# A change to a kernel

A Trainium2 kernel in raw Bass. Each change is traced through the code before it is run; then its result is given, and at the end why.

## The inputs

From the reference program:

~~~python
kernel_name = 'mk_xattn_seq_d1_seqx_r8_61e8bb'
~~~

The reference program's inputs, by name, type and shape:

~~~text
x: float32 [8, 256, 256]
ctx_2048: float32 [8, 1601, 256]
mask_BxS2_bf1: bool [8, 1601]
L0_xattn_ln1_w: float32 [256]
L0_xattn_ln1_b: float32 [256]
L0_xattn_q_w: float32 [256, 256]
L0_xattn_q_b: float32 [256]
L0_xattn_k_w: float32 [256, 256]
L0_xattn_k_b: float32 [256]
L0_xattn_v_w: float32 [256, 256]
L0_xattn_v_b: float32 [256]
L0_xattn_cproj_w: float32 [256, 256]
L0_xattn_cproj_b: float32 [256]
L0_xattn_ln2_w: float32 [256]
L0_xattn_ln2_b: float32 [256]
L0_xattn_fc_w: float32 [256, 1024]
L0_xattn_fc_b: float32 [1024]
L0_xattn_proj_w: float32 [1024, 256]
L0_xattn_proj_b: float32 [256]
~~~

## The kernel

This version passes the check below. Parts that the changes do not touch are left out, as marked.

~~~python
from contextlib import ExitStack
import numpy as np
import concourse.bass as bass
from concourse import mybir
F32 = mybir.dt.float32
F32R = mybir.dt.float32r
BF16 = mybir.dt.bfloat16
U8 = mybir.dt.uint8
I32 = mybir.dt.int32
ALU = mybir.AluOpType
ACT = mybir.ActivationFunctionType
AX = mybir.AxisListType
P = 128
B, LQ, LK, D = 8, 256, 1601, 256
H, HD = 16, 16
INNER = 4 * D
KC = D // P
TOK = B * LQ // P
QT = LQ // P
KT = -(-LK // P)
KP = KT * P
TAIL = LK - (KT - 1) * P
HG = 4
SLOTS = H // HG
HM = P // HD
VW = HD + 1
NT = [3, 3, 3, 4]
CH = len(NT)
T0 = [sum(NT[:c]) for c in range(CH)]
# ... lines 30 to 35 stand in the diff
MASKROW, MAXROW = 3 * HD, 3 * HD + 1
KROWS = MAXROW + 1
SCALE = 1.0 / float(np.sqrt(HD))
# ... lines 39 to 41 left out
TG = 512
NTG = B * LQ // TG
# ... lines 44 to 99 stand in the diff
def build(nc, x, ctx_t, mask, w_kv, w_qc, fc, pj, cols, rows, ident, out):
    stack = ExitStack()
    with stack:
        def sb(name, shape, dt, where=stack):
            return where.enter_context(nc.sbuf_tensor(name, shape, dt))
# ... lines 105 to 111 stand in the diff
        S = stack.enter_context(nc.psum_tensor("S", [P, 4, 512], F32))
        O = stack.enter_context(nc.psum_tensor("O", [P, 2, 512], F32))
        MB = stack.enter_context(nc.psum_tensor("MB", [P, 512], F32))
        XB = stack.enter_context(nc.psum_tensor("XB", [P, 512], F32))
        KB = O[:, 1, :]
# ... lines 117 to 126 left out
        rs1 = sb("rs1", [P, 4, TOK], F32)
# ... lines 128 to 131 left out
        mx = sb("mx", [P, 2, QT, BLK], F32R)
        mxp = sb("mxp", [P, QT, HG, 4], F32)
        mrow = sb("mrow", [P, 2, QT * BLK], F32)
        ot = sb("ot", [P, QBLK, BLK], F32)
# ... lines 136 to 142 stand in the diff
        bv_s, bc_s, pjb_s = (rows_s[:, i, :] for i in range(3))
        mid = ExitStack()
        kst = sb("kst", [P, SLOTS, NJ, KP], F32R, mid)
        qst = sb("qst", [P, SLOTS, NJ, LQ], F32R, mid)
        kst_d, qst_d = kst[:].bitcast(F32), qst[:].bitcast(F32)
        mid.close()
        last = ExitStack()
        g = sb("g", [P, 2, TG], F32, last)
        g_hi = sb("g_hi", [P, NI, TG], F32R, last)
        g_lo = sb("g_lo", [P, NI, TG], F32R, last)
# ... lines 153 to 159 stand in the diff
        mk_f = pr[0:B, 2:4, :].rearrange("p a n -> p (a n)")[:, 0:LK]
# ... lines 161 to 174 stand in the diff
        fc_hi = sb("fc_hi", [P, KC, INNER], F32R, late)
        fc_lo = sb("fc_lo", [P, KC, INNER], F32R, late)
# ... lines 177 to 187 left out
        v_out, q_out = sem("v_out"), sem("q_out")
        mask_out, some_out, some_in, ones_in, mlpw_in, xagain_in = map(
            sem, ("mask_out", "some_out", "some_in", "ones_in", "mlpw_in", "xagain_in"))
        pads_set, w_split, mask_steps = map(sem, ("pads_set", "w_split", "mask_steps"))
        hi_done, lo_done, kh_done, qh_done, ql_done = map(sem, ("hi_done", "lo_done", "kh_done", "qh_done", "ql_done"))
        ln_steps, ln_root = sem("ln_steps"), sem("ln_root")
# ... lines 194 to 197 left out
        kb_ready, kb_taken, mb_ready, mb_taken, xb_ready, xb_taken = map(
            sem, ("kb_ready", "kb_taken", "mb_ready", "mb_taken", "xb_ready", "xb_taken"))
# ... lines 200 to 229 left out
        first = section("first")
        whole = section("whole")
# ... lines 232 to 237 left out
        XA_VAR = 4 * QT + 1
        XB0 = XA_VAR + 5
        XB_VAR = XB0 + 2 * (TOK - 2 * QT) + 1
        def failed(eng):
            eng.wait_ge(flag_done, 1)
# ... lines 243 to 249 stand in the diff
            for g_ in halves:
                r0, h0 = g_ * HALF, HG * (s % 2) + NJ * g_
                eng.dma_start(kst_d[r0:r0 + 2 * HD, s, :, 0:LK], rows_of[:, h0:h0 + NJ, 0:LK]).then_inc(s_.slot_in[s], 16)
                eng.dma_start(kst_d[r0 + 2 * HD:r0 + 3 * HD, s, :, 0:LK], rows_of[0:HD, h0:h0 + NJ, 0:LK]
                              ).then_inc(s_.slot_in[s], 16)
# ... lines 255 to 268 left out
        def first_fill(eng, b, s, halves=range(2)):
            eng.wait_ge(q_out, 32 * (b + 1))
            k_landed(eng, UK * b + CH * (s // 2 + 1))
            if b == 0:
                eng.wait_ge(mask_out, 16)
                eng.wait_ge(ones_in, 16 * 6)
            else:
                eng.wait_ge(first.scores_done, STEPS * (b - 1) + KT * (s + 1))
            fill(eng, first, b, s, halves)
        @block.sync
        def _(sp):
            def store_k(b, mt, c):
                u, t, n = UK * b + CH * mt + c, T0[c] * P, NK[c]
                sp.wait_ge(kb_taken, k_use(b, mt, c) + 1)
                sp.dma_start(k_scr[b, mt, :, :, t:t + n].rearrange("r p t -> p r t"),
                             kpart[:, u % KBUF, :, 0:n].bitcast(F32)).then_inc(k_out[u % KBUF], 16)
# ... lines 285 to 294 left out
            def first_rows(b, s):
                sp.wait_ge(mrow_done, rows_use(b, s) + 1)
                send_rows(first, b, s)
            def constant_rows():
                for r0 in (0, HALF):
                    sp.dma_start(kst_d[r0 + MASKROW:r0 + MASKROW + 1, :, :, LK:KP].rearrange("p s j t -> p (s j) t"),
# ... lines 301 to 308 stand in the diff
            load_ctx(sp, 0, 1)
            load_ctx(sp, 0, 2)
            sp.dma_start(w_qc_s[:], w_qc).then_inc(wqc_in, 16)
            load_ctx(sp, 0, 3)
            sp.dma_start(hid[:, 2 * QT:TOK, :], x[2 * QT:TOK].rearrange("n p d -> p n d")).then_inc(xrest_in, 16)
# ... lines 314 to 326 left out
            first_rows(0, 0)
            first_rows(0, 1)
# ... lines 329 to 349 stand in the diff
                for t in range(TOK):
                    sp.wait_ge(s_.ob_done, t + 1)
                    sp.dma_start(out[t * P:(t + 1) * P, :], ob[:, t % 2, :]).then_inc(s_.out_done[t % 2], 16)
                for i in range(2):
                    sp.wait_ge(s_.out_done[i], 16 * TOK // 2)
            store_out(first)
            sp.wait_ge(v_out, 16 * B)
            with failed(sp):
                for s in range(SLOTS):
                    sp.sem_inc(whole.mrow_in[s], ONE)
                sp.wait_ge(pads_set, 11)
                constant_rows()
                sp.wait_ge(ones_in, 16 * 12)
                sp.dma_start(hid[:], x.rearrange("n p d -> p n d")).then_inc(xagain_in, 16)
                with sp.Fori(0, B) as b:
# ... lines 365 to 372 stand in the diff
                store_out(whole)
        @block.gpsimd
        def _(pool):
            nc.gpsimd.memset(ones[:], 1.0).then_inc(pads_set, 1)
# ... lines 377 to 399 stand in the diff
                rows_ = slice(QT * b, QT * b + QT)
                nc.gpsimd.tensor_tensor(hid[:, rows_, :], hid[:, rows_, :], bc_s.unsqueeze(1).broadcast_to([P, QT, D]),
                                        ALU.add).then_inc(xb_done, 1)
# ... lines 403 to 406 left out
            pool.wait_ge(rows_in, 16)
            x_bias(0)
# ... lines 409 to 415 stand in the diff
            pool.wait_ge(mlpw_in, 32)
# ... lines 417 to 437 left out
        def _(act):
            act.dma_start(mk_u, mask).then_inc(mask_in, 16)
            act.dma_start(cols_s[:], cols).then_inc(cols_in, 16)
            act.dma_start(rows_s[:], rows.partition_broadcast(P)).then_inc(rows_in, 16)
# ... lines 442 to 448 stand in the diff
            def h_root(s_, i, t0, t1):
                act.wait_ge(s_.var_done, i + 1)
                nc.scalar.activation(rs[:, 1, t0:t1], rs[:, 0, t0:t1], ACT.Sqrt).then_inc(s_.root_done, 1)
            def exponential(s_, b, n):
                act.wait_ge(s_.scores_done, STEPS * b + n + 1)
                nc.scalar.activation(pr[:, n % PBUF, :], S[:, 2 * (n % 2):2 * (n % 2) + 2, :]
                                     .rearrange("p a n -> p (a n)"), ACT.Exp).then_inc(s_.exp_done, 1)
            def y_t(s_, c):
                for k in range(KC):
                    act.wait_ge(s_.yt_ready, KC * c + k + 1)
# ... lines 459 to 462 left out
            def gelus(s_):
                for c in range(NTG):
# ... lines 465 to 473 left out
                    if c == 0 and s_ is first:
                        h_root(first, 1, HEAD, TOK)
            def next_ctx(b, c):
# ... lines 477 to 488 stand in the diff
            act.wait_ge(pads_set, 4)
            act.wait_ge(mask_in, 16)
            nc.scalar.activation(mk_f, mk_u, ACT.Copy).then_inc(mask_steps, 1)
# ... lines 492 to 498 left out
            first_fill(act, 0, 0, [1])
            first_fill(act, 0, 1)
# ... lines 501 to 519 stand in the diff
            gelus(first)
            with failed(act):
                with act.Fori(0, B) as b:
                    for n in range(STEPS):
                        exponential(whole, b, n)
                h_root(whole, 0, 0, TOK)
                y_t(whole, 0)
                gelus(whole)
        @block.vector
        def _(dve):
# ... lines 530 to 558 left out
            def x_stats(n):
                nc.vector.bn_stats(st[:, n, :], hid[:, n, :]).then_inc(ln_steps, 1)
# ... lines 561 to 566 left out
            def x_normalise(b):
                for q in range(QT):
                    n = QT * b + q
                    last = nc.vector.tensor_scalar(xn[:, q, :], hid[:, n, :], mv1[:, n, 0:1], rs1[:, 2, n:n + 1],
                                                   ALU.subtract, ALU.mult)
                last.then_inc(xn_done, 1)
            def k_evac(b, mt, c):
# ... lines 574 to 577 left out
                dve.wait_ge(kb_ready, use + 1)
                nc.vector.tensor_scalar(kpart[:, i, 0, 0:n], KB[:, 0:n], bk_s[:, mt:mt + 1], None, ALU.add
                                        ).then_inc(kh_done, 1)
                dve.wait_ge(kh_done, u + 1)
# ... lines 582 to 598 stand in the diff
                    last = nc.vector.tensor_scalar(xT[:, k, :], XB[:, k * LQ:(k + 1) * LQ], ln1_w[:, k:k + 1],
                                                   ln1_b[:, k:k + 1], ALU.mult, ALU.add)
                last.then_inc(xb_taken, 1)
            def q_evac(b, use):
                dve.wait_ge(some_in, 16)
                dve.wait_ge(xb_ready, use + 1)
# ... lines 605 to 615 left out
            def max_evac(b, s, j, kb, mb):
# ... lines 617 to 628 stand in the diff
                    dve.wait_ge(mb_taken, mb + 1)
                    dve.wait_ge(kb_taken, kb + 1)
# ... lines 631 to 638 left out
            def take_o(b, s):
                n = SLOTS * b + s
                if n > 0:
                    dve.wait_ge(good_steps, n + 1)
                    dve.wait_ge(first.att_filled, n)
                dve.wait_ge(first.o_ready, n + 1)
                turn_o().then_inc(first.o_taken, 1)
# ... lines 646 to 656 left out
            def divide(b, s):
                n = SLOTS * b + s
                dve.wait_ge(first.o_taken, n + 1)
                if n >= 2:
                    dve.wait_ge(first.att_done, n // 2)
                quotient(first, n, s)
                if s % 2 == 1:
                    dve.wait_ge(first.att_filled, n + 1)
                    turn_att(s).then_inc(first.att_done, 1)
# ... lines 666 to 670 left out
            def hidden(b, use):
                rows_ = slice(QT * b, QT * b + QT)
                dve.wait_ge(xb_done, b + 1)
                dve.wait_ge(xb_ready, use + 1)
                nc.vector.tensor_tensor(hid[:, rows_, :], XB[:, :].rearrange("p (q d) -> p q d", q=QT), hid[:, rows_, :],
                                        ALU.add).then_inc(xb_taken, 1)
                dve.wait_ge(xb_taken, use + 1)
                h_stats(first, b)
# ... lines 679 to 683 left out
            def rs_rows(r, t0, t1):
                return [r[:, i, t0:t1] for i in range(4)]
# ... lines 686 to 714 left out
            def mlp(s_):
                for c in range(NTG):
# ... lines 717 to 733 left out
                    for t in range(TT):
# ... lines 735 to 738 left out
                        nc.vector.tensor_tensor(ob[:, n % 2, :], O[:, n % 2, 0:D], pjb_s, ALU.add).then_inc(s_.ob_half, 1)
# ... lines 740 to 747 stand in the diff
            nc.vector.memset(mx[:].bitcast(F32), 0.0).then_inc(mx_zeroed, 1)
            nc.vector.memset(att[:], 0.0).then_inc(att_zeroed, 1)
            dve.wait_ge(x_in, 16)
            for n in range(2 * QT):
                x_stats(n)
            x_moments(0, 2 * QT, 2 * QT)
# ... lines 754 to 832 stand in the diff
                    for i, (q, k, w) in enumerate(ALLKEYS):
# ... lines 834 to 869 left out
        def _(pe):
            def product3(dst, w, m):
                terms = [(a, c) for (wh, wl), (mh, ml) in zip(w, m) for a, c in ((wh, mh), (wh, ml), (wl, mh))]
                for i, (a, c) in enumerate(terms):
                    last = nc.tensor.matmul(dst, a, c, start=i == 0, stop=i == len(terms) - 1)
                return last
            def bank_free(taken, uses):
                if uses > 0:
                    pe.wait_ge(taken, uses)
            def k_unit(b, mt, c):
                n, cut = NKE[c], slice(mt * P, (mt + 1) * P)
                if mt == 0:
# ... lines 882 to 895 stand in the diff
                for k in range(KC):
                    for q in range(QT):
                        last = nc.tensor.transpose(XB[:, k * LQ + q * P:k * LQ + (q + 1) * P],
                                                   xn[:, q, k * P:(k + 1) * P], idn[:])
                last.then_inc(xb_ready, 1)
            def q_unit(use):
                bank_free(xb_taken, use)
                for mt in range(2):
                    for k in range(KC):
                        last = nc.tensor.matmul(XB[:, mt * LQ:(mt + 1) * LQ], w_qc_s[:, 0, k, mt * P:(mt + 1) * P],
                                                xT[:, k, :], start=k == 0, stop=k == KC - 1)
                last.then_inc(xb_ready, 1)
# ... lines 908 to 921 left out
            def score_products(s, kt, n):
                for j in range(NJ):
                    for g_ in range(2):
                        rows_ = slice(g_ * HALF, g_ * HALF + KROWS)
                        last = nc.tensor.matmul(S[:, 2 * (n % 2) + g_, j * LQ:(j + 1) * LQ],
                                                kst[rows_, s, j, kt * P:(kt + 1) * P], qst[rows_, s, j, :],
                                                start=True, stop=True)
# ... lines 929 to 935 stand in the diff
            def scores(b, n):
                s, kt = divmod(n, KT)
                if kt == 0:
                    pe.wait_ge(first.mrow_in[s], ROWS_IN * (b + 1))
                if STEPS * b + n >= 2:
                    pe.wait_ge(first.exp_done, STEPS * b + n - 1)
                score_products(s, kt, n).then_inc(first.scores_done, 1)
# ... lines 943 to 949 stand in the diff
                last = value_products(b % 2, s, kt, n)
                if kt == KT - 1:
                    last.then_inc(first.o_ready, 1)
            def cproj_products():
                for q in range(QT):
                    for k in range(KC):
                        last = nc.tensor.matmul(XB[:, q * D:(q + 1) * D], attT[:, k, q * P:(q + 1) * P],
                                                w_qc_s[:, 1, k, :], start=k == 0, stop=k == KC - 1)
                return last
            def cproj(b, use):
                pe.wait_ge(first.att_done, SLOTS // 2 * (b + 1))
                bank_free(xb_taken, use)
                cproj_products().then_inc(xb_ready, 1)
# ... lines 963 to 979 left out
            def mlp(s_):
                for c in range(NTG):
# ... lines 982 to 997 left out
                    for t in range(TT):
# ... lines 999 to 1004 left out
                        for i in range(NI):
# ... lines 1006 to 1008 left out
                            for m, (w, v) in enumerate(((g_hi, pj_hi), (g_hi, pj_lo), (g_lo, pj_hi))):
                                last = nc.tensor.matmul(O[:, n % 2, 0:D], w[:, i, cut], v[:, i, :],
                                                        start=i == 0 and m == 0, stop=i == NI - 1 and m == 2)
                        last.then_inc(s_.pj_ready, 1)
            pe.sem_inc(whole.exp_done, ONE)
# ... lines 1014 to 1075 stand in the diff
                pe.wait_ge(whole.slot_in[s], 16 * (FILLS + 1) * (b + 1))
                for h in range(HG):
# ... lines 1078 to 1083 left out
            with failed(pe):
                pe.wait_ge(again_zeroed, 1)
                with pe.Fori(0, B) as b:
                    for s in range(SLOTS):
                        all_maxima(SLOTS * b + s, b, s)
                        pe.wait_ge(whole.mrow_in[s], ONE + ROWS_IN * (b + 1))
                        for kt in range(KT):
                            n = KT * s + kt
                            pe.wait_ge(whole.exp_done, STEPS * b + n + ONE)
                            score_products(s, kt, n).then_inc(whole.scores_done, 1)
                            pe.wait_ge(whole.exp_done, STEPS * b + n + 1 + ONE)
                            if kt == 0:
                                pe.wait_ge(whole.o_taken, ONE + SLOTS * b + s)
                            last = value_products(0, s, kt, n)
                        last.then_inc(whole.o_ready, 1)
                    pe.wait_ge(whole.att_done, ONE + SLOTS // 2 * b + SLOTS // 2)
                    pe.wait_ge(x_taken, ONE + b)
                    cproj_products().then_inc(x_ready, 1)
# ... lines 1102 to 1138 left out
~~~

## The check

Each version is built for the chip and then run in the instruction-level simulator with its race detector on. The run must end, and the outputs must be finite and agree with the reference within bounds. A version can fail by a data race, a semaphore race, a deadlock, NaN or inf, wrong values, a read of memory that it has not written, or a refusal by the build. The simulator fills memory that was never written with NaN and refuses most reads of bytes that still belong to an earlier tile. The race detector takes semaphore waits and drains, with what follows from them, as order. Queue order serves between TensorE's matmuls and transposes, except in the row-tile case below; on another engine it does not order a compute instruction's write after an earlier compute instruction's read, whatever the distance. It also counts as data races, when nothing orders them, two engines on one PSUM bank and 32-partition quadrant, reads included; two matmuls from different row tiles of one tiling mode into one bank and quadrant; and two Pool instructions in which different Q7 cores both read or both write the same 16 partitions, the cores being counted from each operand's start partition. A wait on an engine's compute instruction covers its earlier compute instructions. Most reads of SBUF or PSUM bytes last written under another tensor's name are refused, padding included.

## Change 1, to the kernel above

~~~diff
--- before.py
+++ after.py
@@ -30,6 +30,7 @@
 NK = [min(LK, (T0[c] + NT[c]) * P) - T0[c] * P for c in range(CH)]
 NKE = [n + n % 2 for n in NK]
 NKM = max(NKE)
+CTX = LK + LK % 2
 CHUNK = [c for c in range(CH) for _ in range(NT[c])]
 HALF = P // 2
 NJ = HG // 2
@@ -44,56 +45,51 @@
 TT = TG // P
 NI = INNER // P
 QG = HG * LQ
-PBUF = 4
+PBUF = 6
 STEPS = SLOTS * KT
-PAIRS = STEPS // 2
+QUADS = STEPS // 4
 SAMPLE = 256
 KBUF = 4
 CTX_AT = [24, 28, 32, 36]
-K_AT = {0: (0, 0), 2: (0, 1), 4: (0, 2), 6: (0, 3), 8: (1, 0), 10: (1, 1), 12: (1, 2), 14: (1, 3)}
-V_AT = {0: 0, 1: 1, 6: 2, 7: 3, 9: 4, 11: 5, 12: 6, 13: 7, 15: 8, 16: 9, 18: 10, 20: 11, 22: 12}
-MAX_AT = {3: (0, 2, 0), 5: (0, 2, 1), 9: (0, 3, 0), 11: (0, 3, 1),
-          15: (1, 0, 0), 17: (1, 0, 1), 21: (1, 1, 0), 23: (1, 1, 1)}
-DIV_AT = {1: SLOTS - 1, 8: 0, 14: 1, 21: 2}
-CPROJ_AT, XT_AT, Q_AT = 3, 4, 5
-XSUMS_AT = {6 + i: 2 * QT + i for i in range(TOK - 2 * QT)}
-YN_AT, YT_AT = 13, 16
-STRADDLE = (7, 20)
+K_AT = {0: (0, 0), 1: (0, 1), 3: (0, 2), 4: (0, 3), 5: (1, 0), 7: (1, 1), 8: (1, 2), 10: (1, 3)}
+V_AT = {0: 0, 5: 1, 6: 2, 9: 3, 10: 4, 11: 5, 12: 6}
+MAX_AT = {1: (0, 2, 0), 2: (0, 2, 1), 5: (0, 3, 0), 6: (0, 3, 1),
+          8: (1, 0, 0), 9: (1, 0, 1), 11: (1, 1, 0), 12: (1, 1, 1)}
+CPROJ_AT, XT_AT, Q_AT = 1, 2, 3
+STRADDLE = {0: 2, 3: 3, 10: 1}
+XSUMS_AT = {3 + i: (2 * QT + 2 * i, 2 * QT + 2 * i + 1) for i in range(TOK // 2 - QT)}
+YN_AT, YT_AT = 8, 9
 BLK = 32
 QBLK = LQ // BLK
-HEAD_K = [(mt, c) for mt in range(2) for c in range(CH)]
-HEAD_MAX = [(s, j) for s in range(2) for j in range(NJ)]
+KV = -(-KT // 2)
+HEAD_K = ["k00", "k01", "k02", "k03", "k10", "k11", "k12", "k13", "m00", "m01", "m10", "m11"]
+HEAD_MAX = ["m00", "m01", "m10", "m11"]
+HEAD_X = ["v0", "xt", "q", "v1", "v2", "v3", "v4", "v5", "v6"]
 class Section:
     pass
-def kb_pairs(b):
-    return sorted([p for p in K_AT if b + 1 < B] + [p for p, (d, _, _) in MAX_AT.items() if b + d < B])
-def mb_pairs(b):
-    return sorted(p for p, (d, _, _) in MAX_AT.items() if b + d < B)
-def xb_pairs(b):
-    return sorted(([CPROJ_AT] if b > 0 else []) + ([XT_AT, Q_AT] + list(V_AT) if b + 1 < B else []))
-def uses_before(head, pairs, b, p):
-    return head + sum(len(pairs(i)) for i in range(b)) + sum(q < p for q in pairs(b))
-KB_HEAD = len(HEAD_K) + len(HEAD_MAX)
-MB_HEAD = len(HEAD_MAX)
-XB_HEAD = KT + 2
-def kb_use(b, p):
-    return uses_before(KB_HEAD, kb_pairs, b, p)
-def mb_use(b, p):
-    return uses_before(MB_HEAD, mb_pairs, b, p)
-def xb_use(b, p):
-    return uses_before(XB_HEAD, xb_pairs, b, p)
-def pair_of(table, what):
-    return [p for p, w in table.items() if w == what][0]
-XB_END = XB_HEAD + sum(len(xb_pairs(b)) for b in range(B))
-MB_END = MB_HEAD + sum(len(mb_pairs(b)) for b in range(B))
-KB_END = KB_HEAD + sum(len(kb_pairs(b)) for b in range(B))
-HEAD_X = ["v0", "v1", "v2", "xt", "q"] + [f"v{t}" for t in range(3, KT)]
+def max_quads(b):
+    return [j for j, (d, _, _) in MAX_AT.items() if b + d < B]
+def k_quads(b):
+    return list(K_AT) if b + 1 < B else []
+def x_quads(b):
+    return ([CPROJ_AT] if b > 0 else []) + ([XT_AT, Q_AT] + list(V_AT) if b + 1 < B else [])
+def uses_before(head, quads, b, j):
+    return head + sum(len(quads(i)) for i in range(b)) + sum(q < j for q in quads(b))
+def mb_use(b, j):
+    return uses_before(len(HEAD_MAX), max_quads, b, j)
+def xb_use(b, j):
+    return uses_before(len(HEAD_X), x_quads, b, j)
+def kb_use_max(b, j):
+    return uses_before(len(HEAD_K), max_quads, b, j) + uses_before(0, k_quads, b, j)
+def kb_use_k(b, j):
+    return uses_before(len(HEAD_K), max_quads, b, j + 1) + uses_before(0, k_quads, b, j)
+def quad_of(table, what):
+    return [j for j, w in table.items() if w == what][0]
+XB_END, MB_END, KB_END = xb_use(B, 0), mb_use(B, 0), kb_use_max(B, 0)
 def k_use(b, mt, c):
-    return HEAD_K.index((mt, c)) if b == 0 else kb_use(b - 1, pair_of(K_AT, (mt, c)))
-def v_use(b, kt):
-    return HEAD_X.index(f"v{kt}") if b == 0 else xb_use(b - 1, pair_of(V_AT, kt))
-def q_use(b):
-    return HEAD_X.index("q") if b == 0 else xb_use(b - 1, Q_AT)
+    return HEAD_K.index(f"k{mt}{c}") if b == 0 else kb_use_k(b - 1, quad_of(K_AT, (mt, c)))
+def v_use(b, i):
+    return HEAD_X.index(f"v{i}") if b == 0 else xb_use(b - 1, quad_of(V_AT, i))
 def rows_use(b, s):
     return SLOTS * b + s
 ALLKEYS = [(q, k, KP // 4) for q in range(QT) for k in range(0, KP, KP // 4)]
@@ -105,7 +101,7 @@
         def sem(name):
             return stack.enter_context(nc.semaphore(name))
         k_scr = nc.dram_tensor("k_scr", [B, 2, 2, P, KP], F32).ap()
-        v_scr = nc.dram_tensor("v_scr", [B, P, SLOTS, KT * HG * VW], F32).ap()
+        v_scr = nc.dram_tensor("v_scr", [B, P, KT, H * VW], F32).ap()
         q_scr = nc.dram_tensor("q_scr", [B, 2, 2, P, LQ], F32).ap()
         mask_scr = nc.dram_tensor("mask_scr", [B, LK], F32).ap()
         some_scr = nc.dram_tensor("some_scr", [1, B], F32).ap()
@@ -136,7 +132,7 @@
         rec = sb("rec", [P, QBLK], F32)
         att = sb("att", [P, QBLK, BLK], F32)
         attT = sb("attT", [P, KC, LQ], F32)
-        ones = sb("ones", [2, LQ], F32)
+        ones = sb("ones", [2, P], F32)
         some_b = sb("some_b", [B, 2], F32)
         ln1_w, ln1_b, ln2_w, ln2_b = (cols_s[:, 2 * i:2 * i + 2] for i in range(4))
         bq_s, bk_s, fcb_s = cols_s[:, 8:10], cols_s[:, 10:12], cols_s[:, 12:20]
@@ -153,7 +149,7 @@
         ob = sb("ob", [P, 2, D], F32, last)
         last.close()
         kst_room = sb("kst_room", [P, SLOTS * NJ * (KP + LQ)], F32)
-        vsl = sb("vsl", [P, 2, SLOTS, KT, HG * VW], F32)
+        vsl = sb("vsl", [P, 2, KT, H * VW], F32)
         pr = sb("pr", [P, PBUF, QG], F32)
         w_raw = pr[:, 0, :].rearrange("p (a k d) -> p a k d", a=2, k=KC)
         mk_u = pr[0:B, 1, :].bitcast(U8)[:, 0:LK]
@@ -161,14 +157,16 @@
         early = ExitStack()
         w_hi = sb("w_hi", [P, 2, KC, D], F32R, early)
         w_lo = sb("w_lo", [P, 2, KC, D], F32R, early)
-        c_hi = sb("c_hi", [P, CH, KC, NKM], F32R, early)
-        cT = sb("cT", [P, CH, KC, NKM], F32, early)
-        c_lo = sb("c_lo", [P, CH, KC, NKM], F32R, early)
+        c_hi = sb("c_hi", [P, KC, CTX], F32R, early)
+        cT = sb("cT", [P, KC, CTX], F32, early)
+        c_lo = sb("c_lo", [P, KC, CTX], F32R, early)
         kpart = sb("kpart", [P, KBUF, 2, NKM], F32R, early)
         qpart = sb("qpart", [P, 2, 2, LQ], F32R, early)
         xn = sb("xn", [P, QT, D], F32, early)
         early.close()
         qf, xT = xn, attT
+        def keys(t, c, n):
+            return t[:, :, T0[c] * P:T0[c] * P + n]
         late = ExitStack()
         fc_raw = sb("fc_raw", [P, KC, INNER], F32, late)
         pj_raw = sb("pj_raw", [P, NI, D], F32, late)
@@ -243,7 +241,7 @@
             return eng.If(eng.value_load(flag[0:1, 0:1], min_val=0, max_val=1) < 1)
         block = stack.enter_context(nc.Block())
         def load_ctx(eng, b, c):
-            eng.dma_start(cT[:, c, :, 0:NK[c]], ctx_t[b, :, :, T0[c] * P:T0[c] * P + NK[c]].rearrange("k p t -> p k t")
+            eng.dma_start(keys(cT, c, NK[c]), ctx_t[b, :, :, T0[c] * P:T0[c] * P + NK[c]].rearrange("k p t -> p k t")
                           ).then_inc(ctx_in[c], 16)
         def fill(eng, s_, b, s, halves=range(2)):
             rows_of = k_scr[bass.ds(b, 1), s // 2].rearrange("o r (d h) t -> (o r d) h t", h=HM)
@@ -301,8 +299,8 @@
                                  ones[0:1, 0:KP - LK].unsqueeze(1).broadcast_to([1, SLOTS * NJ, KP - LK])).then_inc(ones_in, 16)
                     sp.dma_start(kst_d[r0 + MAXROW:r0 + MAXROW + 1, :, :, :].rearrange("p s j (n t) -> p (s j n) t", t=P),
                                  ones[1:2, 0:P].unsqueeze(1).broadcast_to([1, SLOTS * NJ * KT, P])).then_inc(ones_in, 16)
-                    sp.dma_start(qst_d[r0 + MASKROW:r0 + MASKROW + 1, :, :, :].rearrange("p s j t -> p (s j) t"),
-                                 ones[1:2, 0:LQ].unsqueeze(1).broadcast_to([1, SLOTS * NJ, LQ])).then_inc(ones_in, 16)
+                    sp.dma_start(qst_d[r0 + MASKROW:r0 + MASKROW + 1, :, :, :].rearrange("p s j (n t) -> p (s j n) t", t=P),
+                                 ones[1:2, 0:P].unsqueeze(1).broadcast_to([1, SLOTS * NJ * QT, P])).then_inc(ones_in, 16)
             sp.dma_start(w_raw, w_kv).then_inc(wkv_in, 16)
             load_ctx(sp, 0, 0)
             sp.dma_start(hid[:, 0:2 * QT, :], x[0:2 * QT].rearrange("n p d -> p n d")).then_inc(x_in, 16)
@@ -329,21 +327,22 @@
             for b in range(B):
                 first_fill(sp, b, 3)
                 if b + 1 < B:
-                    for c in range(3):
-                        store_k(b + 1, 0, c)
+                    store_k(b + 1, 0, 0)
+                    store_k(b + 1, 0, 1)
                 first_rows(b, 2)
                 if b + 1 < B:
+                    store_k(b + 1, 0, 2)
                     store_q(b + 1)
                     store_k(b + 1, 0, 3)
                     first_fill(sp, b + 1, 0)
                     store_k(b + 1, 1, 0)
-                    store_k(b + 1, 1, 1)
                 first_rows(b, 3)
                 if b + 1 < B:
+                    store_k(b + 1, 1, 1)
+                    first_fill(sp, b + 1, 1)
                     store_k(b + 1, 1, 2)
-                    first_fill(sp, b + 1, 1)
+                    first_rows(b + 1, 0)
                     store_k(b + 1, 1, 3)
-                    first_rows(b + 1, 0)
                     first_fill(sp, b + 1, 2)
                     first_rows(b + 1, 1)
             def store_out(s_):
@@ -365,8 +364,9 @@
                     sp.wait_ge(whole.h_steps, ONE + b)
                     for s in range(SLOTS):
                         fill(sp, whole, b, s)
-                        sp.dma_start(vsl[:, 0, s, :, :].rearrange("p t w -> p (t w)"),
-                                     v_scr[bass.ds(b, 1), :, s, :].rearrange("o p w -> (o p) w")).then_inc(whole.slot_in[s], 16)
+                        sp.dma_start(vsl[:, 0, :, s * HG * VW:(s + 1) * HG * VW],
+                                     v_scr[bass.ds(b, 1), :, :, s * HG * VW:(s + 1) * HG * VW].rearrange("o p t w -> (o p) t w")
+                                     ).then_inc(whole.slot_in[s], 16)
                     for s in range(SLOTS):
                         sp.wait_ge(max_taken, ONE + USES * (SLOTS * b + s + 1))
                         send_rows(whole, b, s)
@@ -377,23 +377,23 @@
             pool.wait_ge(pads_set, 1)
             nc.gpsimd.memset(ones[0:1, :], -MASKED).then_inc(pads_set, 1)
             nc.gpsimd.memset(kst_d[:, :, :, LK:KP], 0.0).then_inc(pads_set, 1)
-            nc.gpsimd.memset(cT[:, CH - 1, :, NK[-1]:NKM], 0.0).then_inc(pads_set, 1)
+            nc.gpsimd.memset(cT[:, :, LK:CTX], 0.0).then_inc(pads_set, 1)
             def v_pads(par, before):
                 pool.wait_ge(pads_set, before)
-                nc.gpsimd.memset(vsl[:, par].rearrange("p s t (h w) -> p (s t h) w", w=VW)[:, :, HD], 1.0).then_inc(pads_set, 1)
+                nc.gpsimd.memset(vsl[:, par].rearrange("p t (h w) -> p (t h) w", w=VW)[:, :, HD], 1.0).then_inc(pads_set, 1)
                 pool.wait_ge(pads_set, before + 1)
-                nc.gpsimd.memset(vsl[64:P, par, :, KT - 1, :], 0.0).then_inc(pads_set, 1)
+                nc.gpsimd.memset(vsl[64:P, par, KT - 1, :], 0.0).then_inc(pads_set, 1)
                 pool.wait_ge(pads_set, before + 2)
-                nc.gpsimd.memset(vsl[64:TAIL, par, :, KT - 1, :], 1.0).then_inc(pads_set, 1)
+                nc.gpsimd.memset(vsl[64:TAIL, par, KT - 1, :], 1.0).then_inc(pads_set, 1)
                 pool.wait_ge(pads_set, before + 3)
             def c_high(b, c):
                 pool.wait_ge(ctx_in[c], 16 * (b + 1))
                 n = NKE[c]
-                nc.gpsimd.tensor_copy(c_hi[:, c, :, 0:n], cT[:, c, :, 0:n]).then_inc(hi_done, 1)
+                nc.gpsimd.tensor_copy(keys(c_hi, c, n), keys(cT, c, n)).then_inc(hi_done, 1)
             def c_low(b, c):
                 pool.wait_ge(hi_done, CH * b + c + 1)
                 n = NKE[c]
-                nc.gpsimd.tensor_tensor(c_lo[:, c, :, 0:n], cT[:, c, :, 0:n], c_hi[:, c, :, 0:n].bitcast(F32),
+                nc.gpsimd.tensor_tensor(keys(c_lo, c, n), keys(cT, c, n), keys(c_hi, c, n).bitcast(F32),
                                         ALU.subtract).then_inc(lo_done, 1)
             def x_bias(b):
                 pool.wait_ge(xn_done, b + 1)
@@ -409,7 +409,7 @@
             for b in range(1, B):
                 for c in range(CH):
                     pool.wait_ge(kb_ready, k_use(b - 1, 1, c) + 1)
-                    pool.wait_ge(xb_ready, v_use(b - 1, T0[c] + NT[c] - 1) + 1)
+                    pool.wait_ge(xb_ready, v_use(b - 1, (T0[c] + NT[c] - 1) // 2) + 1)
                     c_high(b, c)
                     c_low(b, c)
                 x_bias(b)
@@ -442,7 +442,7 @@
             act.dma_start(idn[:], ident).then_inc(idn_in, 16)
             def high(c):
                 act.wait_ge(ctx_in[c], 16)
-                nc.scalar.activation(c_hi[:, c, :, 0:NKE[c]], cT[:, c, :, 0:NKE[c]], ACT.Copy).then_inc(hi_done, 1)
+                nc.scalar.activation(keys(c_hi, c, NKE[c]), keys(cT, c, NKE[c]), ACT.Copy).then_inc(hi_done, 1)
             def x_root(t0, t1, steps):
                 act.wait_ge(ln_steps, steps)
                 nc.scalar.activation(rs1[:, 1, t0:t1], rs1[:, 0, t0:t1], ACT.Sqrt).then_inc(ln_root, 1)
@@ -477,12 +477,12 @@
                 act.wait_ge(lo_done, CH * (b - 1) + c + 1)
                 load_ctx(act, b, c)
             def store_v(b):
-                act.wait_ge(xb_taken, v_use(b, KT - 1) + 1)
-                act.dma_start(v_scr[b], vsl[:, b % 2].rearrange("p s t w -> p s (t w)")).then_inc(v_out, 16)
+                act.wait_ge(xb_taken, v_use(b, KV - 1) + 1)
+                act.dma_start(v_scr[b], vsl[:, b % 2]).then_inc(v_out, 16)
             def load_mlp():
                 k_landed(act, UK * B)
                 act.wait_ge(q_out, 32 * B)
-                act.wait_ge(xb_taken, v_use(B - 1, KT - 1) + 1)
+                act.wait_ge(xb_taken, v_use(B - 1, KV - 1) + 1)
                 act.dma_start(fc_raw[:], fc).then_inc(mlpw_in, 16)
                 act.dma_start(pj_raw[:], pj).then_inc(mlpw_in, 16)
             act.wait_ge(cols_in, 16)
@@ -501,19 +501,17 @@
             first_fill(act, 0, 2)
             for b in range(B):
                 for n in range(STEPS):
-                    if n == 10 and b == 0:
-                        store_v(0)
+                    if n == 10:
+                        store_v(b)
                     if n in CTX_AT and b + 2 < B:
                         next_ctx(b + 2, CTX_AT.index(n))
-                    if n == 48 and b + 1 < B:
-                        store_v(b + 1)
-                    if n == 44 and b + 2 == B:
+                    if n == 4 and b + 1 == B:
                         load_mlp()
-                    if b == 0 and n == 40:
+                    if b == 0 and n == 46:
                         x_root(2 * QT, TOK, XB_VAR)
                     if b == B - 1 and n == 20:
                         h_root(first, 0, 0, HEAD)
-                    if b == B - 1 and n == 2 * YT_AT + 4:
+                    if b == B - 1 and n == 4 * YT_AT + 6:
                         act.wait_ge(mlpw_lo, 2)
                         y_t(first, 0)
                     exponential(first, b, n)
@@ -582,17 +580,19 @@
                 nc.vector.scalar_tensor_tensor(out=kpart[:, i, 1, 0:n], in0=KB[:, 0:n], scalar=bk_s[:, mt:mt + 1],
                                                in1=kpart[:, i, 0, 0:n].bitcast(F32), op0=ALU.add, op1=ALU.subtract
                                                ).then_inc(kb_taken, 1)
-            def v_evac(b, kt):
-                m = TAIL if kt == KT - 1 else P
-                if kt == 0:
+            def v_evac(b, i):
+                tiles = slice(2 * i, min(2 * i + 2, KT))
+                m, n = (P, 2) if i < KV - 1 else (TAIL, 1)
+                if i == 0:
                     dve.wait_ge(pads_set, 7 if b == 0 else 10)
                     if b >= 2:
                         dve.wait_ge(v_out, 16 * (b - 1))
-                dve.wait_ge(xb_ready, v_use(b, kt) + 1)
+                dve.wait_ge(xb_ready, v_use(b, i) + 1)
                 nc.vector.tensor_tensor(
-                    vsl[0:m, b % 2, :, kt, :].rearrange("p s (h w) -> p s h w", w=VW)[:, :, :, 0:HD],
-                    XB[0:m, 0:D].rearrange("p (s h d) -> p s h d", s=SLOTS, d=HD),
-                    bv_s[0:m, :].rearrange("p (s h d) -> p s h d", s=SLOTS, d=HD), ALU.add).then_inc(xb_taken, 1)
+                    vsl[0:m, b % 2, tiles, :].rearrange("p t (h w) -> p t h w", w=VW)[:, :, :, 0:HD],
+                    XB[0:m, 0:n * D].rearrange("p (t h d) -> p t h d", t=n, d=HD),
+                    bv_s[0:m, :].rearrange("p (h d) -> p h d", d=HD).unsqueeze(1).broadcast_to([m, n, H, HD]),
+                    ALU.add).then_inc(xb_taken, 1)
             def xt_evac(use):
                 dve.wait_ge(xb_ready, use + 1)
                 for k in range(KC):
@@ -617,12 +617,12 @@
                 dve.wait_ge(mx_zeroed, 1)
                 if j == 0 and SLOTS * b + s >= 2:
                     dve.wait_ge(mrow_done, SLOTS * b + s - 1)
+                dve.wait_ge(kb_ready, kb + 1)
+                nc.vector.tensor_reduce(mx[:, s % 2, :, NJ + j], KB.rearrange("p (q k) -> p q k", q=QT), AX.X, ALU.max,
+                                        negate=True).then_inc(kb_taken, 1)
                 dve.wait_ge(mb_ready, mb + 1)
                 nc.vector.tensor_reduce(mx[:, s % 2, :, j], MB[:, :].rearrange("p (q k) -> p q k", q=QT), AX.X, ALU.max,
                                         negate=True).then_inc(mb_taken, 1)
-                dve.wait_ge(kb_ready, kb + 1)
-                nc.vector.tensor_reduce(mx[:, s % 2, :, NJ + j], KB.rearrange("p (q k) -> p q k", q=QT), AX.X, ALU.max,
-                                        negate=True).then_inc(kb_taken, 1)
                 if j == NJ - 1:
                     if b > 0 or s >= 2:
                         dve.wait_ge(first.mrow_in[(s + 2) % SLOTS], ROWS_IN * (b if s < 2 else b + 1))
@@ -740,8 +740,6 @@
                         dve.wait_ge(s_.ob_half, n + 1)
                         nc.vector.tensor_tensor(ob[:, n % 2, :], ob[:, n % 2, :], hid[:, n, :], ALU.add
                                                 ).then_inc(s_.ob_done, 1)
-            def head(kt):
-                v_evac(0, kt)
             mask_rows()
             nc.vector.memset(good[:], 1.0).then_inc(good_steps, 1)
             nc.vector.memset(O[:, 0, 0:LQ], 0.0).then_inc(o_zeroed, 1)
@@ -754,79 +752,83 @@
             dve.wait_ge(cols_in, 16)
             dve.wait_ge(rows_in, 16)
             k_evac(0, 0, 0)
-            head(0)
+            newton(rs_rows(rs1, 0, 2 * QT), ln_steps, XA_VAR, ln_root, 1)
             k_evac(0, 0, 1)
-            head(1)
-            newton(rs_rows(rs1, 0, 2 * QT), ln_steps, XA_VAR, ln_root, 1)
+            x_normalise(0)
+            v_evac(0, 0)
+            xt_evac(HEAD_X.index("xt"))
             k_evac(0, 0, 2)
-            head(2)
-            x_normalise(0)
+            q_evac(0, HEAD_X.index("q"))
             k_evac(0, 0, 3)
-            xt_evac(HEAD_X.index("xt"))
-            q_evac(0, HEAD_X.index("q"))
             for c in range(CH):
                 k_evac(0, 1, c)
-                head(3 + c)
-            head(7)
-            max_evac(0, 0, 0, len(HEAD_K), 0)
-            head(8)
-            max_evac(0, 0, 1, len(HEAD_K) + 1, 1)
-            head(9)
-            head(10)
-            max_evac(0, 1, 0, len(HEAD_K) + 2, 2)
-            head(11)
-            max_evac(0, 1, 1, len(HEAD_K) + 3, 3)
-            head(12)
-            def units(b, p):
+                v_evac(0, 1 + c)
+            max_evac(0, 0, 0, HEAD_K.index("m00"), HEAD_MAX.index("m00"))
+            v_evac(0, 5)
+            max_evac(0, 0, 1, HEAD_K.index("m01"), HEAD_MAX.index("m01"))
+            v_evac(0, 6)
+            max_evac(0, 1, 0, HEAD_K.index("m10"), HEAD_MAX.index("m10"))
+            max_evac(0, 1, 1, HEAD_K.index("m11"), HEAD_MAX.index("m11"))
+            def x_units(b, i):
                 more = b + 1 < B
-                if p in MAX_AT and b + MAX_AT[p][0] < B:
-                    d, s, j = MAX_AT[p]
-                    max_evac(b + d, s, j, kb_use(b, p), mb_use(b, p))
-                if p in K_AT and more:
-                    k_evac(b + 1, *K_AT[p])
-                if p in V_AT and more:
-                    v_evac(b + 1, V_AT[p])
-                if p == CPROJ_AT and b > 0:
-                    hidden(b - 1, xb_use(b, p))
-                if p == XT_AT and more:
-                    xt_evac(xb_use(b, p))
-                if p == Q_AT and more:
-                    q_evac(b + 1, xb_use(b, p))
-                if p in DIV_AT and (b > 0 or p > 1):
-                    divide(b - 1 if p == 1 else b, DIV_AT[p])
-            def norms(b, p):
-                if p == 1 and b + 1 < B:
+                if i in V_AT and more:
+                    v_evac(b + 1, V_AT[i])
+                if i == CPROJ_AT and b > 0:
+                    hidden(b - 1, xb_use(b, i))
+                if i == XT_AT and more:
+                    xt_evac(xb_use(b, i))
+                if i == Q_AT and more:
+                    q_evac(b + 1, xb_use(b, i))
+            def norms(b, i):
+                if i == 1 and b + 1 < B:
                     x_normalise(b + 1)
-                if b == 0 and p in XSUMS_AT:
-                    if p == 6:
+                if b == 0 and i in XSUMS_AT:
+                    if i == 3:
                         dve.wait_ge(xrest_in, 16)
-                    x_stats(XSUMS_AT[p])
-                if b == 0 and p == 18:
+                    for n in XSUMS_AT[i]:
+                        x_stats(n)
+                if b == 0 and i == 9:
                     x_moments(2 * QT, TOK, XB0 + TOK - 2 * QT)
-                if b == 0 and p == 24:
+                if b == 0 and i == 12:
                     newton(rs_rows(rs1, 2 * QT, TOK), ln_steps, XB_VAR, ln_root, 2)
-                if b == B - 1 and p == 5:
+                if b == B - 1 and i == 2:
                     dve.wait_ge(first.h_steps, ONE + B - 1)
                     moments(first, 0, HEAD, 0)
-                if b == B - 1 and p == 12:
+                if b == B - 1 and i == 6:
                     newton(rs_rows(rs, 0, HEAD), first.rstd_steps, HEAD, first.root_done, 1)
-                if b == B - 1 and p == YN_AT:
+                if b == B - 1 and i == YN_AT:
                     dve.wait_ge(mlpw_lo, 1)
                     normalise(first, 0)
-                if b == B - 1 and p == YT_AT + 4:
+                if b == B - 1 and i == YT_AT + 2:
                     y_high(first, 0)
             for b in range(B):
-                for p in range(PAIRS):
-                    if p == 7:
+                for i in range(QUADS):
+                    if i in MAX_AT and b + MAX_AT[i][0] < B:
+                        d, s, j = MAX_AT[i]
+                        max_evac(b + d, s, j, kb_use_max(b, i), mb_use(b, i))
+                    if i not in STRADDLE:
+                        x_units(b, i)
+                    if i in K_AT and b + 1 < B:
+                        k_evac(b + 1, *K_AT[i])
+                    if i == 0 and b > 0:
+                        take_o(b - 1, 3)
+                    if i == 3:
                         take_o(b, 0)
-                    if p == 20:
+                    if i == 6:
+                        take_o(b, 1)
+                    if i == 10:
                         take_o(b, 2)
-                    units(b, p)
-                    if p == 13:
-                        take_o(b, 1)
-                    if p == 0 and b > 0:
-                        take_o(b - 1, 3)
-                    norms(b, p)
+                    if i in STRADDLE:
+                        x_units(b, i)
+                    if i == 0 and b > 0:
+                        divide(b - 1, 3)
+                    if i == 3:
+                        divide(b, 0)
+                    if i == 6:
+                        divide(b, 1)
+                    if i == 10:
+                        divide(b, 2)
+                    norms(b, i)
             mlp(first)
             def all_maxima(n, s):
                 for h in range(HG):
@@ -882,14 +884,16 @@
                     pe.wait_ge(lo_done, CH * b + c + 1)
                 bank_free(kb_taken, k_use(b, mt, c))
                 product3(KB[:, 0:n], [(w_hi[:, 0, k, cut], w_lo[:, 0, k, cut]) for k in range(KC)],
-                         [(c_hi[:, c, k, 0:n], c_lo[:, c, k, 0:n]) for k in range(KC)]).then_inc(kb_ready, 1)
-            def v_unit(b, kt):
-                c, m = CHUNK[kt], TAIL if kt == KT - 1 else P
-                cut = slice((kt - T0[c]) * P, (kt - T0[c]) * P + m)
-                pe.wait_ge(lo_done, CH * b + c + 1)
-                bank_free(xb_taken, v_use(b, kt))
-                product3(XB[0:m, 0:D], [(c_hi[:, c, k, cut], c_lo[:, c, k, cut]) for k in range(KC)],
-                         [(w_hi[:, 1, k, :], w_lo[:, 1, k, :]) for k in range(KC)]).then_inc(xb_ready, 1)
+                         [(keys(c_hi, c, n)[:, k], keys(c_lo, c, n)[:, k]) for k in range(KC)]).then_inc(kb_ready, 1)
+            def v_unit(b, i):
+                bank_free(xb_taken, v_use(b, i))
+                for t, kt in enumerate(range(2 * i, min(2 * i + 2, KT))):
+                    c, m = CHUNK[kt], TAIL if kt == KT - 1 else P
+                    cut = slice(kt * P, kt * P + m)
+                    pe.wait_ge(lo_done, CH * b + c + 1)
+                    last = product3(XB[0:m, t * D:(t + 1) * D], [(c_hi[:, k, cut], c_lo[:, k, cut]) for k in range(KC)],
+                                    [(w_hi[:, 1, k, :], w_lo[:, 1, k, :]) for k in range(KC)])
+                last.then_inc(xb_ready, 1)
             def xt_unit(b, use):
                 pe.wait_ge(xn_done, b + 1)
                 bank_free(xb_taken, use)
@@ -929,7 +933,8 @@
                 return last
             def value_products(par, s, kt, n):
                 for h in range(HG):
-                    last = nc.tensor.matmul(O[32 * h:32 * h + VW, 0, 0:LQ], vsl[:, par, s, kt, h * VW:(h + 1) * VW],
+                    last = nc.tensor.matmul(O[32 * h:32 * h + VW, 0, 0:LQ],
+                                            vsl[:, par, kt, (HG * s + h) * VW:(HG * s + h + 1) * VW],
                                             pr[:, n % PBUF, h * LQ:(h + 1) * LQ],
                                             start=kt == 0, stop=kt == KT - 1, skip_group_check=True)
                 return last
@@ -943,7 +948,7 @@
             def values(b, n):
                 s, kt = divmod(n, KT)
                 if n == 0:
-                    pe.wait_ge(xb_taken, v_use(b, KT - 1) + 1)
+                    pe.wait_ge(xb_taken, v_use(b, KV - 1) + 1)
                 if kt == 0 and SLOTS * b + s > 0:
                     pe.wait_ge(first.o_taken, SLOTS * b + s)
                 pe.wait_ge(first.exp_done, STEPS * b + n + 1)
@@ -1014,62 +1019,58 @@
             pe.wait_ge(w_split, 2)
             pe.wait_ge(idn_in, 16)
             k_unit(0, 0, 0)
+            k_unit(0, 0, 1)
             v_unit(0, 0)
-            k_unit(0, 0, 1)
-            v_unit(0, 1)
+            xt_unit(0, HEAD_X.index("xt"))
             k_unit(0, 0, 2)
-            v_unit(0, 2)
-            k_unit(0, 0, 3)
-            xt_unit(0, HEAD_X.index("xt"))
             pe.wait_ge(wqc_in, 16)
             q_unit(HEAD_X.index("q"))
+            k_unit(0, 0, 3)
             for c in range(CH):
                 k_unit(0, 1, c)
-                v_unit(0, 3 + c)
-            v_unit(0, 7)
-            max_unit(0, 0, 0, len(HEAD_K), 0)
-            v_unit(0, 8)
-            max_unit(0, 0, 1, len(HEAD_K) + 1, 1)
-            v_unit(0, 9)
-            v_unit(0, 10)
-            max_unit(0, 1, 0, len(HEAD_K) + 2, 2)
-            v_unit(0, 11)
-            max_unit(0, 1, 1, len(HEAD_K) + 3, 3)
-            v_unit(0, 12)
+                v_unit(0, 1 + c)
+            max_unit(0, 0, 0, HEAD_K.index("m00"), HEAD_MAX.index("m00"))
+            v_unit(0, 5)
+            max_unit(0, 0, 1, HEAD_K.index("m01"), HEAD_MAX.index("m01"))
+            v_unit(0, 6)
+            max_unit(0, 1, 0, HEAD_K.index("m10"), HEAD_MAX.index("m10"))
+            max_unit(0, 1, 1, HEAD_K.index("m11"), HEAD_MAX.index("m11"))
             pe.wait_ge(o_zeroed, 1)
-            def units(b, p):
+            def x_units(b, i):
                 more = b + 1 < B
-                if p in MAX_AT and b + MAX_AT[p][0] < B:
-                    d, s, j = MAX_AT[p]
-                    max_unit(b + d, s, j, kb_use(b, p), mb_use(b, p))
-                if p in K_AT and more:
-                    k_unit(b + 1, *K_AT[p])
-                if p in V_AT and more:
-                    v_unit(b + 1, V_AT[p])
-                if p == CPROJ_AT and b > 0:
-                    cproj(b - 1, xb_use(b, p))
-                if p == XT_AT and more:
-                    xt_unit(b + 1, xb_use(b, p))
-                if p == Q_AT and more:
-                    q_unit(xb_use(b, p))
-                if b == B - 1 and p == YT_AT:
+                if i in V_AT and more:
+                    v_unit(b + 1, V_AT[i])
+                if i == CPROJ_AT and b > 0:
+                    cproj(b - 1, xb_use(b, i))
+                if i == XT_AT and more:
+                    xt_unit(b + 1, xb_use(b, i))
+                if i == Q_AT and more:
+                    q_unit(xb_use(b, i))
+                if b == B - 1 and i == YT_AT:
                     pe.wait_ge(mb_taken, MB_END)
-                    pe.wait_ge(xb_taken, xb_use(b, p))
+                    pe.wait_ge(xb_taken, xb_use(b, i))
                     turn_y(first, 0)
             for b in range(B):
-                for p in range(PAIRS):
-                    for n in (2 * p, 2 * p + 1):
-                        scores(b, n)
-                    before = [(b, n - 2) if n >= 2 else (b - 1, STEPS + n - 2) for n in (2 * p, 2 * p + 1)]
-                    if p in STRADDLE:
-                        values(*before[0])
-                        units(b, p)
-                        values(*before[1])
-                    else:
-                        units(b, p)
-                        if before[0][0] >= 0:
-                            for of_batch, n in before:
-                                values(of_batch, n)
+                for i in range(QUADS):
+                    n = 4 * i
+                    if i in MAX_AT and b + MAX_AT[i][0] < B:
+                        d, s, j = MAX_AT[i]
+                        max_unit(b + d, s, j, kb_use_max(b, i), mb_use(b, i))
+                    scores(b, n)
+                    scores(b, n + 1)
+                    if i not in STRADDLE:
+                        x_units(b, i)
+                    if i in K_AT and b + 1 < B:
+                        k_unit(b + 1, *K_AT[i])
+                    scores(b, n + 2)
+                    scores(b, n + 3)
+                    for m in range(4):
+                        if STRADDLE.get(i) == m:
+                            x_units(b, i)
+                        if n + m >= 2:
+                            values(b, n + m - 2)
+                        elif b > 0:
+                            values(b - 1, STEPS + n + m - 2)
             values(B - 1, STEPS - 2)
             mlp(first)
             def all_maxima(n, b, s):
~~~

### Trace

1. Hunks in order.
- Constants: CTX = 1602. PBUF goes 4 to 6. The 26 pairs become QUADS = 13. K_AT, V_AT, MAX_AT, STRADDLE and the use counters are rebuilt. KV = 7 V units of two key tiles each.
- v_scr and vsl become [.., KT, H*VW]. `ones` shrinks to [2, P]. c_hi, cT and c_lo become [P, KC, CTX], with `keys()` as the view.
- SP: qst rows are filled in pieces of 128; the store, fill and row order is changed; the whole section slices vsl per slot.
- Pool: pad memsets, c_high/c_low views, xb_ready index `//2`.
- ACT: store_v at n == 10 of each batch; load_mlp, x_root and y_t moved.
- DVE: v_evac handles two tiles; max_evac reads KB before MB; head and quad loop rewritten; divides moved.
- PE: v_unit handles two tiles; value_products index; head and quad loop rewritten.

2. Space. pr grows 2*4096 = 8192 bytes. The three context tensors shrink from 3600 to 3204 floats each, 4752 bytes together, and `ones` gives back 512. If the early region is the larger overlay, the net is +2928 bytes.
The printed large items are kst_room 61440, vsl 28288, pr 24576, early 67184 and hid 16384 (its shape inferred from its slices), about 197.9 KB. The small ones, with w_qc_s and rows_s sized from their use, add about 13.4 KB. That is about 211.3 KB against about 212,800 bytes. The remaining declarations (lines 117 to 131) are left out, so the total cannot be formed; it is tight and stays open.

3. Does the two-tile V unit fit its bank and operands? `XB[0:m, t * D:(t + 1) * D]` for t = 0, 1 fills columns 0 to 511, one 2 KiB bank. Group t = 0 is complete before the start of t = 1 clears the bits, so nothing is lost.
v_evac at i = 0 has shape [128, 2, 16, 16], and at i = 6 [65, 1, 16, 16]. The output keeps three free dimensions as before, and a step of 0 appears only on an input. Tile 12 has rows 0 to 64 evacuated; row 64 was preset to 1.0 and its data columns are then overwritten. The operands are legal and the bytes written.

4. Can Pool overwrite c_hi too early? `v_use(b - 1, (T0[c] + NT[c] - 1) // 2)` gives units 1, 2, 4, 6 for last tiles 2, 5, 8, 12. Each unit contains that last tile, and TensorE completes in order. The kb_ready wait covers the K reads. The column pad 1601 is set by `memset(cT[:, :, LK:CTX], 0.0)` and waited for through pads_set 4. Closed.

5. Do the head counts agree? PE issues k00, k01, v0, xt, k02, q, k03, then k1c with v(1+c), then m00, v5, m01, v6, m10, m11. HEAD_K and HEAD_X list the same sequences, and DVE evacuates in that order. `newton` is followed by `k_evac(0, 0, 1)`, whose wait on kh_done covers newton's last write before `x_normalise(0)` reads rs1. That closes the same-engine read-after-write, which the Trainium skill's VectorE page says needs a semaphore.

6. Does the vsl reuse race with old values? v_evac(b+1, 0) in quad 0 of batch b writes the parity that batch b-1 used. STRADDLE[0] = 2 puts v_unit after values(b-1, 50) and (b-1, 51) on PE, and v_evac waits on that unit's xb_ready. The v_out wait covers the store. Closed.

7. O turns. Slot 0 ends at value 12, position 14: quad 3, m = 2, with STRADDLE 3. Slot 1 ends at position 27, quad 6, m = 3. Slot 2 ends at position 40, quad 10, m = 0. Slot 3 ends in the next quad 0, m = 1. The take_o calls stand in quads 3, 6, 10 and 0, before the o_taken waits at positions 15, 28, 41 and next quad 0 m = 2. No cycle appears. attT/xT also holds: cproj quad 1, xt quad 2, q quad 3, and the first turn_att only in quad 6.

8. SP order: rows(b, 2) need quad 2, store (0, 2) quad 3, store (0, 3) quad 4, rows(b, 3) quad 6, first_fill(b+1, 1) scores to step 25 (quad 6), rows(b+1, 0) quad 9, store (1, 3) quad 10, rows(b+1, 1) quad 12. These are monotone, and max units at 8 and 11 follow their fills. ACT's x_root at n = 46 needs only DVE quad 9. No deadlock on the printed lines.

9. Are pr buffers free when ScalarE writes them? The write is `pr[:, n % PBUF, :]`, whose only wait is `act.wait_ge(s_.scores_done, STEPS * b + n + 1)`. The read is `pr[:, n % PBUF, ...]` in value_products. So freedom must follow from PE order before scores(n).
Inside a batch, quad i issues scores 4i to 4i+3 and only then values 4i-2 to 4i+1. At scores(4i+3), values up to 4i-3 are complete, so the distance is exactly 6. Middle trip i = 5: exp(23) writes buffer 5, last read by values(17), finished in quad 4. It fits.

10. Now the batch boundary. n is the local step, and STEPS = 52. 52 % 4 = 0, so the old ring ran on without a break; 52 % 6 = 4, so with PBUF = 6 the ring restarts out of phase.
The last steps 48, 49, 50, 51 of batch b sit in buffers 0, 1, 2, 3. Batch b+1 steps 0, 1, 2, 3 again take 0, 1, 2, 3.
Quad 12 of batch b ends with values 46 to 49, so buffers 0 and 1 are free. Quad 0 of batch b+1 on PE is scores 0, 1, then k_unit, then scores 2, 3, and only then `values(b - 1, STEPS + n + m - 2)`, that is values(b, 50) and (b, 51).

11. Does anything hold exp(b+1, 2) until values(b, 50) has read buffer 2? exponential waits for scores(b+1, 2), issued before values(b, 50). values waits `first.exp_done, STEPS * b + n + 1`, the old exp only. ACT's extra waits in that loop are at n = 10, n = 4 of the last batch, CTX_AT, 46, 20 and 42; none falls at n = 2 or 3. The S banks order only later scores. So ScalarE may write pr[:, 2] while TensorE reads it, and pr[:, 3] against values(b, 51) likewise. The first meeting is between batches 0 and 1, and it recurs at all seven boundaries.

12. The whole section: each scores(n) is issued after values(n-1), and the last values of a batch precede the next scores. The phase break does no harm there.

13. Weighing. The unordered ACT write and PE read of pr at each batch boundary holds on every schedule, since no semaphore path joins them. The race detector should report it before the final comparison, where wrong values might also appear. The open space total is a lesser risk, as the growth is partly paid back. Forecast: a data race on pr, buffers 2 and 3, at the step from batch 0 to batch 1.

Verdict before the run: it fails with a data race (chance of passing: 4 in 100).

### Result

The version failed with a data race.

~~~text
RaceCondition: Single-core race (core 0)
READ(pr) without proper synchronization with prior op WRITE(pr) which is Activation instruction #100, but this READ is only synchronized with Activation instructions through #99.
Prior Instruction I-1624 : ACT Activation wait:S[first_scores_done]>=55 out=[dt.float32@pr_set+2048:[[6144, 128], [1, 1024]]] in=[dt.float32@S_set:[[2048, 128], [1, 1024]], 0, 1, 0] func=ActivationFunctionType.Exp  update:S[first_exp_done]++1
Current Instruction I-6621 :  PE Matmult wait:S[first_exp_done]>=51 out=[dt.float32@O_set:[[1024, 17], [1, 256]]] in=[dt.float32@pr_set+2048:[[6144, 128], [1, 256]], dt.float32@vsl_set+3196:[[7072, 128], [1, 17]]] start_tensor_calc=False stop_tensor_calc=False tile_size=(128, 32) tile_position=(0, 0) 
~~~

## Trying a fix

Steps 10 and 11 found it: prior I-1624, waiting first_scores_done>=55, is exp(1, 2) writing pr+2048, buffer 2; current I-6621, waiting first_exp_done>=51, is values(0, 50). The repair must index pr by the running step in both writer and reader, which keeps PBUF = 6.

~~~diff
--- before.py
+++ after.py
@@ -515,5 +515,5 @@
                         act.wait_ge(mlpw_lo, 2)
                         y_t(first, 0)
-                    exponential(first, b, n)
+                    exponential(first, 0, STEPS * b + n)
             gelus(first)
             with failed(act):
@@ -953,5 +953,5 @@
                     pe.wait_ge(first.o_taken, SLOTS * b + s)
                 pe.wait_ge(first.exp_done, STEPS * b + n + 1)
-                last = value_products(b % 2, s, kt, n)
+                last = value_products(b % 2, s, kt, STEPS * b + n)
                 if kt == KT - 1:
                     last.then_inc(first.o_ready, 1)
~~~

At running step 4i+3 the write follows values 4i-3, exactly six back, and 52 % 4 = 0 carries this across batches. The semaphore count is unchanged, and 52 is even, so the S halves match. No space is added, and the whole section keeps its local index on both sides. The remaining risk is a fault in later batches that the race hid, such as the moved load_mlp or turn_y; the printed waits show none. Chance of passing: 87 in 100.

The patched version passed the check.

The run bears out the cause: with both indices on the running step, the race is gone and the outputs agree with the reference, though the patched version was not run on a chip. The risk named in the forecast, a later fault in `load_mlp` or `turn_y`, did not show. The patch cures the fault. It adds no wait and gives up neither an overlap nor a part of the change. The fix text says that the repair "must" index by the running step, and that is too strong. By the printed order, issuing `values(b - 1, 50)` and `values(b - 1, 51)` before `scores(b, 2)` would also order the reads before the writes, but it would give up some overlap. That was not run.

## Why change 1 failed

The rule is that a buffer that one engine reads may be rewritten by another engine only after a wait that covers its last read. Here that wait comes solely through `scores_done` and PE's own order, so it covers every step of a quad only at a reuse distance of at least six; steps 4i+2 and 4i+3 need five and six. The local index cut that distance to four at a batch boundary. Before the change, 52 % 4 = 0 kept the distance at four everywhere, which was as deep as the pair order needed.

A chip could be harmed (not run): score 3 waits for the exponential of step 1, after which ACT may overwrite buffer 2 before or while PE reads it. The Trainium skill's architecture overview states that engines run in parallel and synchronize only through semaphores.

The trace in hindsight. Steps 10 and 11 decided it: the phase break "52 % 6 = 4", then the missing wait before the overwrite of buffer 2.

Step 1 is loose in "7 V units of two key tiles each": with 13 tiles the seventh unit holds one, as step 3 has it. In step 7, "the first turn_att only in quad 6" holds for a batch's own slots; for b > 0 the loop also runs one in quad 0, through `divide(b - 1, 3)`, ahead of the cproj unit in quad 1.

Step 2 guessed some shapes and left the total open; the runs settle that the program fits. Steps 7 and 8 lean partly on left-out bodies such as `turn_att` and `k_landed`; the patched version's pass shows no deadlock there.

To carry over. When a ring's depth changes, check whether the step count per outer iteration is a multiple of the new depth wherever the index restarts each iteration while earlier reads are still pending. If it is not, the reuse distance of some buffers shrinks at that boundary, and the waits must cover the shorter distance, or the index must run on.
